# A change to a kernel

A Trainium2 kernel in raw Bass. Each change is traced through the code before it is run; then its result is given, and at the end why.

## The inputs

The reference program's inputs, by name, type and shape:

~~~text
L0_attn_x: float32 [16, 256, 128]
L0_attn_wq: float32 [128, 128]
L0_attn_bq: float32 [128]
L0_attn_wk: float32 [128, 128]
L0_attn_bk: float32 [128]
L0_attn_wv: float32 [128, 128]
L0_attn_bv: float32 [128]
L0_attn_wo: float32 [128, 128]
L0_attn_bo: float32 [128]
L0_attn_wi1: float32 [64, 128]
L0_attn_bi1: float32 [64]
L0_attn_wi2: float32 [1, 64]
L0_attn_bi2: float32 [1]
L0_ffn_wg: float32 [128, 8]
L0_ffn_w1: float32 [8, 128, 256]
L0_ffn_w3: float32 [8, 128, 256]
L0_ffn_w2: float32 [8, 256, 128]
L1_attn_w_qkv: float32 [128, 3072]
L1_attn_w_out: float32 [1024, 128]
L1_ffn_gate_w: float32 [8, 128]
L1_ffn_w_up: float32 [8, 256, 128]
L1_ffn_w_down: float32 [8, 128, 256]
L1_ffn_expert_bias: float32 [8]
L2_attn_Wq: float32 [128, 128]
L2_attn_Wk: float32 [128, 128]
L2_attn_Wv: float32 [128, 128]
L2_attn_Wqkv: float32 [384, 128]
L2_attn_bqkv: float32 [384]
L2_attn_Wop: float32 [32, 128]
L2_attn_W2: float32 [1, 32]
L2_attn_b2: float32 [1]
L2_ffn_w1_w: float32 [512, 128]
L2_ffn_w1_s: float32 [512]
L2_ffn_w2_w: float32 [512, 128]
L2_ffn_w2_s: float32 [512]
L2_ffn_h1_w: float32 [512, 512]
L2_ffn_h1_s: float32 [512]
L2_ffn_h2_w: float32 [512, 512]
L2_ffn_h2_s: float32 [512]
L2_ffn_w3_w: float32 [128, 512]
L2_ffn_w3_s: float32 [128]
L3_attn_Wq: float32 [128, 1024]
L3_attn_Wk: float32 [128, 1024]
L3_attn_Wv: float32 [128, 1024]
L3_attn_Wo: float32 [1024, 128]
L3_attn_bo: float32 [128]
L3_ffn_kernel: float32 [128, 128]
L3_ffn_bias: float32 [128]
L3_ffn_a: float32 [128, 16]
L3_ffn_b: float32 [16, 128]
~~~

## The kernel

This version passes the check below. Parts that the changes do not touch are left out, as marked.

~~~python
import numpy as np
import concourse.bass as bass
from concourse import mybir
from contextlib import ExitStack
B, S, D = 16, 256, 128
TILES = B * S // 128
PASSES = B // 2
H0, HD0 = 16, 8
KEEP = int(S * 0.3)
E0, CAP, HID0 = 8, 512, 256
ROW = D + E0
HEADS, HD = 16, 64
E1, HID1 = 8, 256
# ... lines 14 to 36 left out
def width(pack):
    return sum(n for _, n in PACKS[pack])
# ... lines 39 to 48 left out
def program(nc, ins, out):
    F32, BF16, U32, I32 = mybir.dt.float32, mybir.dt.bfloat16, mybir.dt.uint32, mybir.dt.int32
    ALU, ACT, AX = mybir.AluOpType, mybir.ActivationFunctionType, mybir.AxisListType.X
    ctx = ExitStack()
    with ctx:
        address = {}
        def sb(name, cols, dt=F32):
            made = ctx.enter_context(nc.sbuf_tensor(name, [128, cols], dt))
            if dt == F32:
                address[name] = nc.sbuf_base - 4 * cols
            return made
        def rounded(name, array, start, *shape):
            n = int(np.prod(shape))
            v = nc.alloc_sbuf_tensor_at(name, [128, n], mybir.dt.float32r, offset=address[array] + 4 * start, align_bytes=4)[:, :]
            return v.rearrange("p (a b) -> p a b", b=shape[1]) if len(shape) == 2 else v
# ... lines 64 to 73 left out
        def sem(name):
            return ctx.enter_context(nc.semaphore(name))
        def views(region, pack):
            got, at = {}, 0
            for name, n in PACKS[pack]:
                got[name] = region[:, at:at + n]
                at += n
            return got
        x_t = sb("x_sb", (TILES + 4) * D)
        x_sb = x_t[:, :].rearrange("p (t d) -> p t d", d=D)
        regions = {p: sb("w_" + p, width(p)) for p in ("const", "l0", "f0", "l1", "l2")}
        regions["l3"] = regions["f0"]
        W = {p: views(regions[p], p) for p in ("const", "l0", "f0", "l1", "l2", "l3")}
        qk_t = sb("qk", 4 * HEADS * HD)
        qk_raw = {"qk1": qk_t[:, 0:2 * HEADS * HD], "qk3": qk_t[:, 2 * HEADS * HD:]}
        mask1, mask3 = sb("mask1", 384, BF16), sb("mask3", 384, BF16)
# ... lines 90 to 95 stand in the diff
        C = W["const"]
        ident = C["ident"]
        top = [0]
        def carve(*shape):
            n = int(np.prod(shape))
            v = work[:, top[0]:top[0] + n]
            top[0] += n
            assert top[0] <= 19000, top[0]
            if len(shape) == 2:
                v = v.rearrange("p (a b) -> p a b", b=shape[1])
            if len(shape) == 3:
                v = v.rearrange("p (a b c) -> p a b c", b=shape[1], c=shape[2])
            return v
# ... lines 109 to 112 left out
        w_in, w_all = {}, {}
        for packs in LOADS:
            for p in packs:
                w_in[p], w_all[p] = (sem("in_" + "_".join(packs)) if p == packs[0] else w_in[packs[0]]), 16 * len(packs)
        phase_end = sem("phase_end")
        weights_split, qk_rest, weights_rest = sem("weights_split"), sem("qk_rest"), sem("weights_rest")
# ... lines 119 to 125 stand in the diff
            eng.drain().then_inc(phase_end, 1)
            eng.wait_ge(phase_end, 4 * n)
        pe_prog, act_prog, dve_prog, pool_prog, sp_prog = [], [], [], [], []
        def arena(region, cols):
            at = [0]
            def take(*shape):
# ... lines 132 to 134 left out
                assert at[0] <= cols, (at[0], cols)
# ... lines 136 to 144 left out
        u32 = lambda ap: ap.bitcast(U32)
        CT = CAP // 128
        ROUNDS = 15
# ... lines 148 to 150 left out
        top[0] = 0
        xn_all = carve(TILES, D)
        scratch_b = top[0]
# ... lines 154 to 163 stand in the diff
        t_bits, cand, kept3, kept, cnt3 = carve(1), carve(3), carve(3), carve(1), carve(3)
        pos, hi = carve(256), carve(256)
        eq8 = carve(256 * CT).bitcast(BF16).rearrange("p (j a c) -> p j a c", a=2, c=CT)
        lo16 = carve(128).bitcast(BF16).rearrange("p (i b e) -> p i b e", b=B, e=E0)
# ... lines 168 to 174 stand in the diff
        in_l2 = arena(regions["l2"], width("l2"))
        PT0 = in_l2(H0, 256)
        vblk = [in_l2(4, 128) for _ in range(3)]
        qT = [in_l2(256) for _ in range(2)]
        in_qk = arena(qk_t, 4 * HEADS * HD)
        in_l1 = arena(regions["l1"], width("l1"))
# ... lines 181 to 183 left out
        st_all, mv_all = in_l1(TILES, 6), in_l1(TILES, 2)
# ... lines 185 to 200 left out
        x_part = [sem(f"x_in{c}") for c in range(4)]
        ident_in = sem("ident_in")
        g_set, d_set, g_stat, g_agg, g_var, g_pow = sem("g_set"), sem("d_set"), sem("g_stat"), sem("g_agg"), sem("g_var"), sem("g_pow")
        g_xn, g_tr, g_xT, g_lg, g_lgT, g_lgn, g_h, g_hd, g_im, g_row = (sem("g_" + n) for n in (
            "normed", "turned", "turned_out", "logits", "logits_out", "logits_turned", "hidden", "hidden_out", "importance", "importance_out"))
        g_sm, g_ex, g_sct, g_bv = sem("g_softmax"), sem("g_exps"), sem("g_scores_turned"), sem("g_bias")
        g_own, g_ownc, g_xnp, g_id = sem("g_own_turned"), sem("g_own_out"), sem("g_normed_pool"), sem("g_ident16")
        a_order = sem("a_order")
        a_sel, a_A, a_qe, a_xse, a_B, a_kse, a_kb, a_va, a_vbe = (sem("a_" + n) for n in (
            "kept", "queries_kept", "queries_out", "kept_out", "values_keys", "keys_out", "key_blocks", "values_out", "value_blocks"))
        a_s, a_sub, a_exp, a_pt, a_pte, a_o, a_nrm, a_out, a_x, a_bias = (sem("a_" + n) for n in (
            "scores", "shifted", "exps", "turned", "turned_out", "heads", "normed", "output", "added", "biased"))
# ... lines 213 to 218 stand in the diff
            xv = ins["x"].rearrange("b (i p) d -> p (b i) d", p=128)
            sp.dma_start(x_sb[:, 0:8, :], xv[:, 0:8, :]).then_inc(x_part[0], 16)
            sp.dma_start(regions["const"][:, 0:128], ins["const"][:, 0:128]).then_inc(ident_in, 16)
            sp.dma_start(x_sb[:, 8:16, :], xv[:, 8:16, :]).then_inc(x_part[1], 16)
            sp.dma_start(regions["l0"][:, :], ins["l0"]).then_inc(w_in["l0"], 16)
            for c in (2, 3):
                sp.dma_start(x_sb[:, 8 * c:8 * c + 8, :], xv[:, 8 * c:8 * c + 8, :]).then_inc(x_part[c], 16)
            sp.dma_start(regions["const"][:, 128:], ins["const"][:, 128:]).then_inc(w_in["const"], 16)
            sp.dma_start(regions["f0"][:, :], ins["f0"]).then_inc(w_in["f0"], 16)
        def sp_rows(sp):
            sp.wait_ge(g_xn, TILES // 4)
            sp.wait_ge(g_xnp, 4)
            sp.dma_start(rows_v[:, :, 0:D], xn_all[:, :, :]).then_inc(rows_out, 16)
            sp.wait_ge(g_sm, 8)
# ... lines 233 to 238 stand in the diff
            pool.memset(x_sb[:, TILES:, :], 0.0).then_inc(g_set, 1)
            pool.wait_ge(g_set, 3)
            for c in range(4):
# ... lines 242 to 244 left out
                for t in range(8 * c + 5, 8 * c + 8):
                    last = pool.tensor_scalar(xn_all[:, t, :], x_sb[:, t, :], mv_all[:, t, 0:1], rstd_all[:, t:t + 1], ALU.subtract, ALU.mult)
# ... lines 247 to 252 left out
            def value_blocks(c):
                pool.wait_ge(a_va, c + 1)
# ... lines 255 to 257 left out
            def biased(c):
                tt = slice(2 * c, 2 * c + 2)
                pool.tensor_tensor(x_sb[:, tt, :], x_sb[:, tt, :], spread(bo_eff.unsqueeze(1), 2, D), ALU.add).then_inc(a_bias, 1)
            pool.wait_ge(w_in["const"], 16)
# ... lines 262 to 264 left out
            pool.wait_ge(g_xn, TILES // 4)
            for t in range(B):
                if t + 1 < B:
# ... lines 268 to 271 left out
            pool.wait_ge(rows_out, 48)
            for e in range(E0):
                if e >= 3:
# ... lines 275 to 280 stand in the diff
                act.wait_ge(g_tr, h + 1)
                act.activation(xnT_all[:, 512 * h:512 * h + 512], PS[h % 2][:, :], ACT.Copy).then_inc(g_xT, 1)
            def hidden_out(k):
# ... lines 284 to 291 left out
            def logits_out(n):
                act.wait_ge(g_lg, n + 1)
                act.activation(lgT[n], PS[2 + n][:, :], ACT.Copy).then_inc(g_lgT, 1)
            act.wait_ge(ident_in, 16)
            act.activation(ident16[:, :], ident, ACT.Copy).then_inc(g_id, 1)
            act.wait_ge(w_in["l0"], 16)
# ... lines 298 to 315 left out
            def queries_kept_out(c):
                act.wait_ge(a_A, c + 1)
                need(act, a_B, c - 1)
                act.activation(xselT[c % 2], PS[7][:, 256:256 + KEEP], ACT.Copy).then_inc(a_xse, 1)
                need(act, a_s, 2 * (c - 1))
                act.activation(qT[c % 2], PS[7][:, 0:256], ACT.Identity, bias=L["bq"]).then_inc(a_qe, 1)
            def keys_out(c):
# ... lines 323 to 326 left out
                act.activation(vals[c % 2][0:KEEP], PS[7][0:KEEP, 0:128], ACT.Copy).then_inc(a_va, 1)
            def exps(c, q):
                w = P0[c % 2][q]
                act.wait_ge(a_sub, 2 * c + q + 1)
                act.activation(w, w, ACT.Exp, scale=float(1 / np.sqrt(HD0))).then_inc(a_exp, 1)
            def turned_out(c, groups):
                for j in groups:
                    act.wait_ge(a_pt, 8 * c + j + 1)
                    if j == 0:
                        need(act, a_o, c)
                    act.activation(PT0[0:KEEP, 2 * j:2 * j + 2, :].rearrange("p c t -> p (c t)"), PS[4 + j % 2][0:KEEP, :], ACT.Copy).then_inc(a_pte, 1)
# ... lines 338 to 341 left out
            for t in range(B):
                if t + 1 < B:
                    queries_kept_out(t + 1)
                if t:
                    turned_out(t - 1, range(0, 4))
                if t:
                    turned_out(t - 1, range(4, 8))
                if t + 1 < B:
# ... lines 350 to 356 stand in the diff
            def link(ins):
                k[0] += 1
                ins.then_inc(a_order, 1)
                dve.wait_ge(a_order, k[0])
            def normed(c):
                dve.wait_ge(g_pow, c + 1)
                for t in range(8 * c, 8 * c + 5):
                    last = dve.tensor_scalar(xn_all[:, t, :], x_sb[:, t, :], mv_all[:, t, 0:1], rstd_all[:, t:t + 1], ALU.subtract, ALU.mult)
# ... lines 365 to 379 left out
            def shifted(c, q):
# ... lines 381 to 383 left out
                dve.tensor_tensor(P0[c % 2][q].rearrange("p (g h) k -> p g h k", h=GROUP), SCORES,
                                  spread(mx0[q].rearrange("p (g h) -> p g h", h=GROUP).unsqueeze(3), 4, GROUP, KEEP), ALU.subtract).then_inc(a_sub, 1)
# ... lines 386 to 397 left out
            def decide(r):
                if r % 2:
                    dve.wait_ge(a_A, (r + 1) // 2 + 2)
                    dve.wait_ge(a_qe, (r + 1) // 2 + 2)
                else:
                    dve.wait_ge(a_B, r // 2 + 2)
                    dve.wait_ge(a_va, r // 2 + 2)
                link(dve.scalar_tensor_tensor(u32(kept3), PS[7][:, 500:503], CAP - 0.5, u32(C["bits"][:, 3 * r:3 * r + 3]), ALU.is_ge, ALU.mult))
                dve.sem_inc(a_dec, 1)
# ... lines 407 to 462 left out
            def heads_normed(c):
                dve.wait_ge(a_o, c + 1)
                need(dve, a_out, c - 1)
                link(dve.reciprocal(rs, PS[6][:, 256:512]))
                dve.tensor_tensor(oT0[c % 2], PS[6][:, 0:256], rs, ALU.mult).then_inc(a_nrm, 1)
            def added(c):
                tt = slice(2 * c, 2 * c + 2)
                dve.wait_ge(a_out, c + 1)
                dve.wait_ge(a_bias, c + 1)
                dve.tensor_tensor(x_sb[:, tt, :], x_sb[:, tt, :], PS[6][:, 256:512].rearrange("p (t d) -> p t d", d=D), ALU.add).then_inc(a_x, 1)
# ... lines 473 to 498 left out
            for n in range(2):
# ... lines 500 to 504 left out
                dve.tensor_tensor(halves(lg_all, n).rearrange("p (g c) e -> p c g e", c=4), logits, spread(mx.unsqueeze(3), 4, 4, E0),
                                  ALU.subtract).then_inc(g_sm, 1)
# ... lines 507 to 509 left out
            dve.tensor_reduce(sm_all, ex_all, AX, ALU.add).then_inc(g_sm, 1)
# ... lines 511 to 518 left out
            for t in range(B):
                shifted(t, 0)
                if t == 0:
                    dve.wait_ge(g_bv, 2)
                    dve.tensor_tensor(bo_eff, PS[6][:, 256:384], L["bo"], ALU.add).then_inc(g_bv, 1)
# ... lines 524 to 547 left out
                if 2 * t < ROUNDS:
                    decide(2 * t)
                if 2 * t + 1 < ROUNDS:
# ... lines 551 to 553 left out
                if OH_FROM <= t < OH_FROM + 4:
                    list_sum(2 * (t - OH_FROM))
                if t == LIST_STEP + 1:
# ... lines 557 to 566 stand in the diff
                pe.wait_ge(g_xn, h + 1)
                need(pe, g_xnp, (h + 1) // 2)
                need(pe, g_xT, h - 1)
                for n in range(4):
                    last = pe.transpose(PS[h % 2][:, n * 128:(n + 1) * 128], xn_all[:, 4 * h + n, :], ident)
                last.then_inc(g_tr, 1)
# ... lines 573 to 597 left out
            def logits_turned(n):
                pe.wait_ge(g_lgT, n + 1)
                pe.wait_ge(g_xT, TILES // 4)
# ... lines 601 to 667 left out
            def weights_turned(c, groups):
                pe.wait_ge(a_exp, 2 * c + 2)
                for j in groups:
                    need(pe, a_pte, 8 * c + j - 1)
                    if c == LIST_STEP + 1 and j == 0:
                        pe.wait_ge(b_pos, 2)
                    for h in range(2):
                        for q in range(2):
                            last = pe.transpose(PS[4 + j % 2][0:KEEP, h * 256 + q * 128:h * 256 + (q + 1) * 128], P0[c % 2][q][:, 2 * j + h, :], ident)
                    last.then_inc(a_pt, 1)
            def heads(c):
                pe.wait_ge(a_pte, 8 * c + 8)
                pe.wait_ge(a_vbe, c + 1)
                need(pe, a_x, c)
                for n, to in ((0, slice(0, 256)), (1, slice(256, 512))):
                    for j in range(4):
                        for g in range(4):
                            d = slice(32 * g, 32 * g + 32)
                            w = vblk[c % 3][0:KEEP, j, d] if n == 0 else C["vsel"][0:KEEP, j * 128 + 32 * g:j * 128 + 32 * g + 32]
                            last = pe.matmul(PS[6][d, to], w, PT0[0:KEEP, GROUP * g + j, :], start=(j == 0), stop=(j == 3), skip_group_check=True)
                last.then_inc(a_o, 1)
            def output(c):
                pe.wait_ge(a_nrm, c + 1)
                for n in range(2):
                    last = pe.matmul(PS[6][:, 256 + n * 128:256 + (n + 1) * 128], oT0[c % 2][:, n * 128:(n + 1) * 128], L["woT"], start=True, stop=True,
                                     skip_group_check=True)
                last.then_inc(a_out, 1)
            pe.wait_ge(ident_in, 16)
            pe.wait_ge(w_in["l0"], 16)
# ... lines 697 to 717 left out
            pe.wait_ge(w_in["const"], 16)
# ... lines 719 to 722 left out
            for t in range(B):
# ... lines 724 to 740 left out
                if t >= 2:
                    output(t - 2)
                if t:
                    weights_turned(t - 1, range(4, 8))
                if t + 1 < B:
                    values_keys(t + 1)
                if t == LIST_STEP + 1:
                    pe.wait_ge(b_list, 3)
                    pe.wait_ge(a_pte, 8 * t - 1)
                    for n in range(2):
                        last = pe.transpose(PS[4][:, n * 128:(n + 1) * 128], cum[:, n * 128:(n + 1) * 128], ident)
# ... lines 752 to 778 stand in the diff
                    dve.wait_ge(b_tr, e - 1)
                for t in range(CT):
# ... lines 781 to 795 stand in the diff
                    dve.wait_ge(b_up, u + 1)
# ... lines 797 to 833 stand in the diff
                    act.wait_ge(b_up, u + 1)
# ... lines 835 to 846 stand in the diff
                    pe.wait_ge(b_xe, e - 1)
# ... lines 848 to 853 stand in the diff
                    pe.wait_ge(b_y, e - 1)
                for t in range(CT):
                    for c in range(2):
# ... lines 857 to 883 stand in the diff
        def attention(name, layer, qk, mask, pack, phase, last_layer):
            L = W[pack]
            moe = not last_layer
            F = lambda n: f"{name}_{n}"
            wide = HEADS * HD
            top[0] = 0
            xnc, st, mv, ve, rstd = carve(2, D), carve(2, 6), carve(2, 2), carve(2), carve(2)
            xnT = [carve(256) for _ in range(2)]
            xn_at = top[0]
            carve(4, 256)
# ... lines 894 to 907 stand in the diff
            pt = [carve(384) for _ in range(4)]
            ot = [carve(HEADS // 2, 256) for _ in range(2)]
            nmx, sm, rc = carve(4, 2), carve(4, 2), carve(4, 2)
            if moe:
# ... lines 912 to 917 stand in the diff
            m_from = 0 if moe else 128
            Q0, Q1 = slice(256, 384), slice(0, 256)
            MISC = []
            for s in STEPS:
                MISC.append((s, "q", s))
                for n, at in ((1, 6), (2, 14)):
                    if s == at:
                        MISC.append((s, "t", n))
# ... lines 926 to 971 left out
            else:
                ln_b, pre_q = sig("biased", 2, 2), sem("pre_q")
            w_hi, w_lo, w_rest = 4 * (layer == 3), 2 * (layer == 3), 2 * (layer == 3)
            def pe_(pe):
# ... lines 976 to 978 left out
                def turn():
                    for t in range(2):
                        mm = pe.transpose(side[:, t * 128:(t + 1) * 128], xnc[:, t, :], ident)
                    return mm
# ... lines 983 to 997 left out
                def output(n):
                    for j in range(HEADS // 2):
                        for t in range(2):
                            mm = pe.matmul(side[:, t * 128:(t + 1) * 128], ot[n][:, j, t * 128:(t + 1) * 128],
                                           L["wout"][:, j * 128:(j + 1) * 128], start=(j == 0 and t == 0),
                                           stop=(moe and j == HEADS // 2 - 1), skip_group_check=True)
                    if last_layer:
                        for t in range(2):
                            mm = pe.matmul(side[:, t * 128:(t + 1) * 128], xnT[n][:, t * 128:(t + 1) * 128], w_eff,
                                           start=False, stop=True, skip_group_check=True)
                    return mm
# ... lines 1009 to 1034 left out
                def step(i, s, least):
# ... lines 1036 to 1075 left out
                    if moe and u >= least:
                        e, p = u % E1, u // E1 % 2
                        if u in (1, NP):
                            pe.wait_ge(weights_rest, w_rest + 2)
# ... lines 1080 to 1099 left out
                turn().then_inc(full_("t"), 1)
                pe.wait_ge(qk_rest, w_lo + 2)
                pe.wait_ge(weights_rest, w_rest + 1)
                for s in range(NP, NP + FIRST):
                    step(-1, s, NP)
                pe.wait_ge(*free(-1, "o", 1))
                pe.sem_inc(full_("o"), 1)
                for i in range(PASSES):
# ... lines 1108 to 1125 stand in the diff
                        for g in (2 * j, 2 * j + 1):
                            act.wait_ge(s_mx.s, s_mx.at(i, g))
                            act.wait_ge(s_t.s, s_t.at(i, g - 4))
# ... lines 1129 to 1132 left out
                    if j >= least:
                        act.wait_ge(s_pv.s, s_pv.at(i, 2 * j + 1))
                        act.wait_ge(*made(i, "o", j // 8 - 2))
                        act.activation(ot[j // 8 % 2][:, j % 8, :], PS[5][:, 0:256], ACT.Copy).then_inc(s_ot.s, 1)
# ... lines 1137 to 1141 left out
                    for at, kind, n in MISC:
# ... lines 1143 to 1145 left out
                        if kind == "q":
                            act.wait_ge(s_f.s, s_f.at(i, 2 * n - 3))
                            act.activation(qp[n % 2], PS[BANK["q"]][:, :], ACT.Copy).then_inc(empty_(kind), 1)
                        if kind == "t":
                            turned_out(n % 2)
                        if kind == "g":
                            act.wait_ge(g_w.s, g_w.at(i, n - 2))
                            act.activation(ex, side[:, 0:2 * E1].rearrange("p (t e) -> p t e", e=E1), ACT.Exp, scale=-1.0).then_inc(empty_(kind), 1)
# ... lines 1154 to 1158 left out
            def dve_(dve):
                k = [0]
                def mark(ins):
                    k[0] += 1
                    ins.then_inc(dv.s, 1)
# ... lines 1164 to 1177 left out
                def normed(tile):
                    for t in range(2):
                        ins = dve.tensor_scalar(xnc[:, t, :], x_sb[:, tile + t, :], mv[:, t, 0:1], rstd[:, t:t + 1], ALU.subtract, ALU.mult)
                    ins.then_inc(ln_x.s, 1)
                def rest(p):
                    dve.tensor_tensor(x_lo[p], xnT[p], x_hi[p].bitcast(F32), ALU.subtract).then_inc(x_s.s, 1)
                if last_layer:
                    dve.wait_ge(w_in[pack], w_all[pack])
# ... lines 1186 to 1191 left out
                    dve.tensor_scalar(w_eff, L["kernel"], scl[:, 1:2], 1.5 * 2 ** 23, ALU.mult, ALU.add).then_inc(pre_q, 1)
                    dve.wait_ge(pre_q, 5)
                    dve.tensor_scalar(w_eff, w_eff, 1.5 * 2 ** 23, -8.0, ALU.subtract, ALU.max).then_inc(pre_q, 1)
                    dve.wait_ge(pre_q, 6)
                    dve.tensor_scalar(w_eff, w_eff, 7.0, scl[:, 0:1], ALU.min, ALU.mult).then_inc(pre_q, 1)
                    dve.tensor_tensor(brow, L["bias"], L["bo"], ALU.add).then_inc(pre_q, 1)
                    dve.wait_ge(pre_q, 8)
# ... lines 1199 to 1209 stand in the diff
                    dve.tensor_tensor(w_eff, w_eff, PS[2][:, 0:128], ALU.add).then_inc(pre_q, 1)
                    dve.wait_ge(pre_q, 9)
                LN = ((0, 10, 4), (1, NP + 2, 6))
                def step(i, s, least):
# ... lines 1214 to 1244 left out
                    for at, kind, n in MISC:
# ... lines 1246 to 1255 left out
                        if kind == "g":
# ... lines 1257 to 1268 left out
                            dve.wait_ge(f_x.s, f_x.at(i, E1 * (n - 1) - 1))
# ... lines 1270 to 1272 left out
                    if moe and u >= least:
                        e, w = u % E1, wt2[u // E1 % 2]
                        dve.wait_ge(f_d.s, f_d.at(i, u))
                        dve.wait_ge(g_w.s, g_w.at(i, u // E1 - 2))
                        dve.wait_ge(f_x.s, f_x.at(i, u - 1))
                        for t in range(2):
                            row_ = x_sb[:, 4 * i + 2 * (u // E1) + t, :]
                            ins = dve.scalar_tensor_tensor(row_, PS[7][:, t * 128:(t + 1) * 128], w[:, t, e:e + 1], row_, ALU.mult, ALU.add)
                        ins.then_inc(f_x.s, 1)
                    for at, kind, n in MISC:
                        if at == s and kind == "o" and not least:
                            dve.wait_ge(*made(i, kind, n))
                            if moe:
                                dve.wait_ge(f_x.s, f_x.at(i, E1 * n + E1 - 1))
# ... lines 1287 to 1289 left out
                            dve.tensor_tensor(x_sb[:, tt, :], x_sb[:, tt, :], side.rearrange("p (t d) -> p t d", d=D),
                                              ALU.add).then_inc(empty_(kind), 1)
# ... lines 1292 to 1301 left out
            def pool_(pool):
                if last_layer:
# ... lines 1304 to 1308 left out
                def bias(tile):
                    tt = bass.ds(tile, 2)
# ... lines 1311 to 1321 stand in the diff
                def step(i, s, least):
                    j = s - 2
                    if j >= least:
                        for g in (2 * j, 2 * j + 1):
                            pool.wait_ge(s_rc.s, s_rc.at(i, g))
                            for q, cols in enumerate((Q0, Q1)):
                                w = pr[g % 4][:, cols]
                                ins = pool.tensor_tensor(w, w, spread(rc[:, g % 4, q:q + 1], w.shape[1]), ALU.mult)
                            ins.then_inc(s_nm.s, 1)
# ... lines 1331 to 1347 left out
            def sp_(sp):
                if layer == 1:
                    sp.wait_ge(phase_end, 4 * (phase - 1))
                    sp.dma_start(regions["l2"][:, :], ins["l2"]).then_inc(w_in["l2"], 16)
                    sp.dma_start(regions["l3"][:, 0:width("l3")], ins["l3"]).then_inc(w_in["l3"], 16)
            pe_prog.append(pe_)
            act_prog.append(act_)
# ... lines 1355 to 1361 stand in the diff
            xnc, st, mv, ve, rstd = carve(4, D), carve(4, 6), carve(4, 2), carve(4), carve(4)
            xnT, qin, rq, qT = carve(512), carve(512), carve(512), carve(512)
            kb = carve(G2, 512)
# ... lines 1365 to 1395 left out
            pre, pre_k = sem("l2_pre"), sem("l2_pre_k")
            def pe_(pe):
                pe.wait_ge(w_in["l2"], w_all["l2"])
                pe.matmul(PS[0][:, 0:1], L["wop"][0:32, :], L["w2c"][0:32, :], start=True, stop=True).then_inc(pre, 1)
                def turn():
                    for t in range(4):
                        mm = pe.transpose(PS[4][:, t * 128:(t + 1) * 128], xnc[:, t, :], ident)
                    mm.then_inc(m_f.s, 1)
# ... lines 1404 to 1407 left out
                with pe.Fori(0, PASSES) as i:
                    def free(n):
                        pe.wait_ge(m_e.s, m_e.at(i, place[n] - 1))
                    def up(c, which=range(2)):
                        if c == 0 and which[0] == 0:
                            pe.wait_ge(f_jg.s, f_jg.at(i, -1))
                        if c >= 2:
                            pe.wait_ge(dv.s, dv.at(i, c - 2))
                        for n in which:
                            mm = pe.matmul(PS[UP_BANKS[c % 2][n]][:, :], L[("w1", "w2")[n]][:, c * 128:(c + 1) * 128], xnT, start=True, stop=True)
                        if which[-1] == 1:
                            mm.then_inc(f_ab.s, 1)
# ... lines 1420 to 1590 left out
            def dve_(dve):
# ... lines 1592 to 1623 left out
                w3 = L["w3"].rearrange("p (c d) -> p c d", d=D)
# ... lines 1625 to 1629 left out
                with dve.Fori(0, PASSES) as i:
# ... lines 1631 to 1636 left out
                    def gated(c):
                        dve.wait_ge(f_s.s, f_s.at(i, c))
                        if c == 0:
                            dve.wait_ge(f_i.s, f_i.at(i, -1))
                        dve.scalar_tensor_tensor(h0[:, c, :], PS[UP_BANKS[c % 2][1]][:, :], L["s2"][:, c:c + 1], sa[c % 2], ALU.mult, ALU.mult).then_inc(dv.s, 1)
                        k[0] += 1
# ... lines 1643 to 1675 left out
                    def turned_out(*which):
                        for n in which:
                            dve.wait_ge(t_f.s, t_f.at(i, n))
                            dve.wait_ge(pv.s, pv.at(i, n - G2))
                            dve.tensor_copy(pt[n % G2], PS[(3, 4)[n % 2]][:, 0:384]).then_inc(t_e.s, 1)
# ... lines 1681 to 1697 left out
                    dve.tensor_tensor(x_sb[:, tt, :], x_sb[:, tt, :], PS[2][:, :].rearrange("p (t d) -> p t d", d=D), ALU.add).then_inc(o_e.s, 1)
                    assert k[0] == dv.n, (k[0], dv.n)
            def pool_(pool):
# ... lines 1701 to 1703 left out
                for n, w in enumerate(("h1", "h2")):
                    pool.wait_ge(pre, PRE - 2)
                    pool.tensor_tensor(lo_w[n], L[w], hi_w[n].bitcast(F32), ALU.subtract).then_inc(pre, 1)
# ... lines 1707 to 1714 left out
            pe_prog.append(pe_)
            act_prog.append(act_)
            dve_prog.append(dve_)
# ... lines 1718 to 1724 stand in the diff
            sp.wait_ge(stored, 16)
        block = ctx.enter_context(nc.Block())
        def run(eng, prog):
# ... lines 1728 to 1731 left out
        def _(sp):
            for phase in sp_prog:
# ... lines 1734 to 1747 left out
def lay_out(a):
# ... lines 1749 to 1763 left out
    be = np.arange(128)
# ... lines 1765 to 1781 left out
    f0 = {k: a["L0_ffn_" + k].transpose(1, 0, 2).reshape(128, -1) for k in ("w1", "w3")}
    f0["w2"] = chunks(a["L0_ffn_w2"].reshape(-1, D))
    l1 = {"wv": a["L1_attn_w_qkv"][:, 2048:], "wout": chunks(a["L1_attn_w_out"]),
# ... lines 1785 to 1794 left out
    qk1 = {"wq": a["L1_attn_w_qkv"][:, :1024], "wk": a["L1_attn_w_qkv"][:, 1024:2048]}
    qk3 = {"wq": a["L3_attn_Wq"], "wk": a["L3_attn_Wk"]}
# ... lines 1797 to 1803 left out
    l3 = {"wv": a["L3_attn_Wv"], "wout": chunks(a["L3_attn_Wo"]), "kernel": a["L3_ffn_kernel"], "bias": rows(a["L3_ffn_bias"]),
# ... lines 1805 to 1811 left out
def kernel(**inputs):
# ... lines 1813 to 1816 left out
    ins = {n: nc.dram_tensor(f"in_{n}", v.shape, mybir.dt.float32, kind="ExternalInput").ap() for n, v in arrays.items()}
# ... lines 1818 to 1821 left out
~~~

## The check

Each version is built for the chip and then run in the instruction-level simulator with its race detector on. The run must end, and the outputs must be finite and agree with the reference within bounds. A version can fail by a data race, a semaphore race, a deadlock, NaN or inf, wrong values, a read of memory that it has not written, or a refusal by the build. The simulator fills memory that was never written with NaN and refuses most reads of bytes that still belong to an earlier tile.

## Change 1, to the kernel above

~~~diff
--- before.py
+++ after.py
@@ -90,6 +90,7 @@
         ident16 = sb("ident16", 128, BF16)
         half, one = sb("minus_half", 32), sb("one", 1)
         fresh = sb("fresh", E1 * HID1)
+        values1 = sb("values1", HEADS * HD)
         work = sb("work", 19000)
         PS_all = ctx.enter_context(nc.psum_tensor("bank", [128, 8 * 512], F32))
         PS = [PS_all[:, 512 * j:512 * (j + 1)] for j in range(8)]
@@ -119,7 +120,8 @@
         stored = sem("stored")
         rows_d = nc.dram_tensor("normed_rows", (B * S, ROW), F32, kind="Internal").ap()
         res_d = nc.dram_tensor("residual", (B * S, D), F32, kind="Internal").ap()
-        rows_v, res_v = (d.rearrange("(t p) c -> p t c", p=128) for d in (rows_d, res_d))
+        acc_d = nc.dram_tensor("even_experts", (B * S, D), F32, kind="Internal").ap()
+        rows_v, res_v, acc_v = (d.rearrange("(t p) c -> p t c", p=128) for d in (rows_d, res_d, acc_d))
         rows_out = sem("rows_out")
         out_v = out.rearrange("b (i p) d -> p (b i) d", p=128)
         def close(eng, n):
@@ -154,10 +156,13 @@
         rows_at = top[0]
         rows_all = carve(TILES * D)
         carve(E0 * CT * ROW - TILES * D)
-        xg = work[:, rows_at:rows_at + E0 * CT * ROW].rearrange("p (t c) -> p t c", c=ROW)
+        xg_cols = work[:, rows_at:rows_at + E0 * CT * ROW]
+        xg = xg_cols.rearrange("p (t c) -> p t c", c=ROW)
+        SPLIT1_AT = 19000 - 2 * HEADS * HD
         xnT_at = top[0]
         xnT_all = carve(TILES * D)
         scT = carve(2, 128)
+        idx = carve(E0 * CT).bitcast(U32)
         scT_f = scT.rearrange("p i t -> p (i t)")
         ones256, eq, gt, cum = carve(256), carve(256), carve(256), carve(256)
         eqn, allow, offs, ngt, total, first = (carve(1) for _ in range(6))
@@ -168,7 +173,6 @@
         lists16 = carve(256 * CT * 2).bitcast(BF16).rearrange("p (j a k w) -> p j a k w", a=2, k=CT, w=2)
         lists_rhs = lists16.rearrange("p (i b e) a k w -> p i b e a (k w)", b=B, e=E0)
         iota16, zero16 = carve(64).bitcast(BF16), carve(64).bitcast(BF16)
-        idx = carve(E0 * CT).bitcast(U32)
         bo_eff = carve(128)
         oh_t = fresh[:, :]
         oh = [fresh[:, n * E0 * 32:(n + 1) * E0 * 32].bitcast(BF16).rearrange("p (e s) -> p e s", s=64) for n in range(OH_BUFS)]
@@ -213,6 +217,7 @@
         a_find, a_dec = sem("a_find"), sem("a_decided")
         b_list, b_oh, b_ohu, b_idx, b_pos = sem("b_list"), sem("b_onehot"), sem("b_onehot_used"), sem("b_idx"), sem("b_pos")
         b_got = [sem(f"b_got{e}") for e in range(3)]
+        b_zero = sem("b_zero")
         def sp_load(sp):
             for s in sigs:
                 sp.sem_inc(s.s, s.n)
@@ -233,6 +238,10 @@
             for n in range(2):
                 sp.dma_start(rows_v.rearrange("p (b i) c -> p i b c", i=2)[:, n, :, D:ROW], sc_nat[:, n, :, :]).then_inc(rows_out, 16)
             sp.wait_ge(rows_out, 48)
+            sp.wait_ge(g_set, 3)
+            for k in range(TILES // 4):
+                sp.dma_start(acc_v[:, 4 * k:4 * k + 4, :], x_sb[:, TILES:, :]).then_inc(b_zero, 16)
+            sp.wait_ge(b_zero, 16 * TILES // 4)
         def pool_layer0(pool):
             pool.memset(half[:, :], -0.5).then_inc(g_set, 1)
             pool.memset(one[:, :], 1.0).then_inc(g_set, 1)
@@ -275,6 +284,7 @@
                     pool.wait_ge(b_got[e % 3], 16 * CT * (e // 3))
                 for t in range(CT):
                     pool.indirect_dma_start(xg[:, CT * e + t, :], None, rows_d, slot(e, t)).then_inc(b_got[e % 3], 16)
+            experts_pool(pool)
         def act_layer0(act):
             L = W["l0"]
             def rows_turned_out(h):
@@ -350,7 +360,7 @@
                     keys_out(t + 1)
                 exps(t, 0)
                 exps(t, 1)
-            turned_out(B - 1, range(8))
+            experts_act(act, turned_out)
         def dve_layer0(dve):
             L = W["l0"]
             k = [0]
@@ -557,10 +567,7 @@
                     list_rows()
                 if OH_FROM <= t < OH_FROM + 4:
                     onehots(2 * (t - OH_FROM) + 1)
-            heads_normed(B - 2)
-            added(B - 2)
-            heads_normed(B - 1)
-            added(B - 1)
+            experts_dve(dve, heads_normed, added)
         def pe_layer0(pe):
             L = W["l0"]
             def turn(h):
@@ -752,27 +759,27 @@
                     last.then_inc(b_pos, 1)
                 if t:
                     heads(t - 1)
-            output(B - 2)
-            weights_turned(B - 1, range(8))
-            heads(B - 1)
-            output(B - 1)
+            experts_pe(pe, weights_turned, heads, output)
         slot = lambda e, t: bass.IndirectOffsetOnAxis(ap=idx[:, CT * e + t:CT * e + t + 1], axis=0)
-        sp_prog.append(sp_load)
-        sp_prog.append(sp_rows)
-        pe_prog.append(pe_layer0)
-        act_prog.append(act_layer0)
-        dve_prog.append(dve_layer0)
-        pool_prog.append(pool_layer0)
         in_xn, in_xnT = arena(work[:, 0:scratch_b], scratch_b), arena(work[:, xnT_at:xnT_at + TILES * D], TILES * D)
         xs = [in_xn(CT, D) for _ in range(2)]
         xeT = [in_xn(512) for _ in range(2)]
         sa = [in_xn(512) for _ in range(2)]
         y = [in_xn(CT, D) for _ in range(2)]
         hh = [in_xnT(2, 512) for _ in range(2)]
-        b_acc, b_added, x_back = sem("b_acc"), sem("b_added"), sem("x_back")
+        acc_back = xg_cols[:, 0:TILES * D]
+        b_acc, x_back, acc_in, x_sum = sem("b_acc"), sem("x_back"), sem("even_experts_in"), sem("x_sum")
+        b_added = [sem("b_added_even"), sem("b_added_odd")]
         b_xs, b_tr, b_xe, b_up, b_sa, b_g, b_dn, b_y = (sem("b_" + n) for n in ("scaled", "turned", "turned_out", "up", "silu", "gated", "down", "y"))
         masks_raw = regions["l2"][:, 0:width("masks")]
-        def dve_ffn0(dve):
+        WIDE = HEADS * HD
+        raw1 = views(qk_raw["qk1"], "qk1")
+        qk_hi1, wv_hi1 = rounded("l1_qk_hi", "work", SPLIT1_AT, 2, WIDE), rounded("l1_wv_hi", "values1", 0, WIDE)
+        qk_lo1, wv_lo1 = rounded("l1_qk_lo", "qk", 0, 2, WIDE), rounded("l1_wv_lo", "w_l1", 0, WIDE)
+        up_hi1, up_lo1 = rounded("l1_up_hi", "fresh", 0, E1 * HID1), rounded("l1_up_lo", "w_l1", 2 * WIDE, E1 * HID1)
+        split1 = qk_hi1, wv_hi1, qk_lo1, wv_lo1, up_hi1, up_lo1
+        L1 = W["l1"]
+        def experts_dve(dve, heads_normed, added):
             def scaled(e):
                 dve.wait_ge(b_got[e % 3], 16 * CT * (e // 3 + 1))
                 if e >= 2:
@@ -781,15 +788,7 @@
                     r = xg[:, CT * e + t, :]
                     last = dve.tensor_scalar(xs[e % 2][:, t, :], r[:, 0:D], r[:, D + e:D + e + 1], None, ALU.mult)
                 last.then_inc(b_xs, 1)
-            def out_(e):
-                dve.wait_ge(b_dn, e + 1)
-                if e >= 2:
-                    dve.wait_ge(b_added, 16 * CT * (e - 1))
-                dve.tensor_copy(y[e % 2].rearrange("p t d -> p (t d)"), PS[6 + e % 2][:, :]).then_inc(b_y, 1)
-            scaled(0)
-            for e in range(E0):
-                if e + 1 < E0:
-                    scaled(e + 1)
+            def gated(e):
                 for c in range(2):
                     u = 2 * e + c
                     dve.wait_ge(b_sa, u + 1)
@@ -797,37 +796,79 @@
                     if e >= 2:
                         dve.wait_ge(b_dn, e - 1)
                     dve.tensor_tensor(hh[e % 2][:, c, :], sa[c], PS[4 + c][:, :], ALU.mult).then_inc(b_g, 1)
-                if e >= 1:
-                    out_(e - 1)
+            def out_(e):
+                dve.wait_ge(b_dn, e + 1)
+                if e >= 2:
+                    dve.wait_ge(b_added[e % 2], 16 * CT * (e // 2))
+                dve.tensor_copy(y[e % 2].rearrange("p t d -> p (t d)"), PS[6 + e % 2][:, :]).then_inc(b_y, 1)
+            dve.wait_ge(a_A, B)
+            heads_normed(B - 2)
+            scaled(0)
+            added(B - 2)
+            scaled(1)
+            heads_normed(B - 1)
+            gated(0)
+            added(B - 1)
+            for e in range(1, E0):
+                if e + 1 < E0:
+                    scaled(e + 1)
+                gated(e)
+                out_(e - 1)
+                if e == 5:
+                    dve.wait_ge(weights_split, 1)
+                    dve.scalar_tensor_tensor(qk_lo1[:, 0, :], raw1["wq"], HD ** -0.5, qk_hi1[:, 0, :].bitcast(F32), ALU.mult, ALU.subtract).then_inc(qk_rest, 1)
+                if e == 6:
+                    dve.wait_ge(weights_split, 2)
+                    dve.tensor_tensor(qk_lo1[:, 1, :], raw1["wk"], qk_hi1[:, 1, :].bitcast(F32), ALU.subtract).then_inc(qk_rest, 1)
+                    dve.wait_ge(weights_split, 3)
+                    dve.tensor_tensor(wv_lo1, L1["wv"], wv_hi1.bitcast(F32), ALU.subtract).then_inc(weights_rest, 1)
             out_(E0 - 1)
-            dve.wait_ge(x_back, 64)
-        def pool_ffn0(pool):
-            pool.wait_ge(b_acc, 16)
+            dve.wait_ge(weights_split, 4)
+            dve.tensor_tensor(up_lo1, L1["up"], up_hi1.bitcast(F32), ALU.subtract).then_inc(weights_rest, 1)
+            dve.wait_ge(acc_in, 16)
+            for c in (0, 1, 2):
+                dve.wait_ge(x_back, 16 * (c + 1))
+                dve.tensor_tensor(x_sb[:, 8 * c:8 * c + 8, :], x_sb[:, 8 * c:8 * c + 8, :],
+                                  acc_back[:, 1024 * c:1024 * c + 1024].rearrange("p (t d) -> p t d", d=D), ALU.add).then_inc(x_sum, 1)
+            dve.wait_ge(x_sum, 3)
+        def experts_pool(pool):
+            pool.wait_ge(b_zero, 16 * TILES // 4)
             for e in range(E0):
+                if e == 1:
+                    pool.wait_ge(b_acc, 16)
                 pool.wait_ge(b_y, e + 1)
-                if e:
-                    pool.wait_ge(b_added, 16 * CT * e)
+                if e >= 2:
+                    pool.wait_ge(b_added[e % 2], 16 * CT * (e // 2))
                 for t in range(CT):
-                    pool.indirect_dma_start(res_d, slot(e, t), y[e % 2][:, t, :], None, compute_op=ALU.add).then_inc(b_added, 16)
+                    pool.indirect_dma_start(res_d if e % 2 else acc_d, slot(e, t), y[e % 2][:, t, :], None, compute_op=ALU.add).then_inc(b_added[e % 2], 16)
+            pool.wait_ge(acc_in, 16)
+            pool.wait_ge(x_back, 64)
+            pool.tensor_tensor(x_sb[:, 24:32, :], x_sb[:, 24:32, :], acc_back[:, 3072:4096].rearrange("p (t d) -> p t d", d=D), ALU.add)
         def sp_ffn0(sp):
-            sp.wait_ge(phase_end, 4)
+            sp.wait_ge(a_x, B)
             sp.dma_start(res_v, x_sb[:, 0:TILES, :]).then_inc(b_acc, 16)
+            sp.dma_start(qk_raw["qk1"], ins["qk1"]).then_inc(w_in["qk1"], 16)
             sp.dma_start(regions["l1"][:, :], ins["l1"]).then_inc(w_in["l1"], 16)
             sp.dma_start(masks_raw, ins["masks"]).then_inc(w_in["masks"], 16)
-            for qk in ("qk1", "qk3"):
-                sp.dma_start(qk_raw[qk], ins[qk]).then_inc(w_in[qk], 16)
-            sp.wait_ge(b_added, 16 * CT * E0)
+            sp.dma_start(qk_raw["qk3"], ins["qk3"]).then_inc(w_in["qk3"], 16)
+            sp.wait_ge(b_xs, E0)
+            sp.wait_ge(b_added[0], 16 * CT * E0 // 2)
+            sp.dma_start(acc_back.rearrange("p (t d) -> p t d", d=D), acc_v).then_inc(acc_in, 16)
+            sp.wait_ge(b_added[1], 16 * CT * E0 // 2)
+            sp.wait_ge(b_acc, 16)
             for c in range(4):
                 sp.dma_start(x_sb[:, 8 * c:8 * c + 8, :], res_v[:, 8 * c:8 * c + 8, :]).then_inc(x_back, 16)
-        def act_ffn0(act):
+        def experts_act(act, turned_out):
             def evac(e):
                 act.wait_ge(b_tr, e + 1)
                 if e >= 2:
                     act.wait_ge(b_up, 2 * e - 2)
                 act.activation(xeT[e % 2], PS[e % 2][:, :], ACT.Copy).then_inc(b_xe, 1)
             evac(0)
+            turned_out(B - 1, range(8))
+            evac(1)
             for e in range(E0):
-                if e + 1 < E0:
+                if 0 < e and e + 1 < E0:
                     evac(e + 1)
                 for c in range(2):
                     u = 2 * e + c
@@ -835,12 +876,20 @@
                     if u >= 2:
                         act.wait_ge(b_g, u - 1)
                     act.activation(sa[c], PS[2 + c][:, :], ACT.Silu).then_inc(b_sa, 1)
+                if e == 4:
+                    act.wait_ge(w_in["qk1"], w_all["qk1"])
+                    act.activation(qk_hi1[:, 0, :], raw1["wq"], ACT.Copy, scale=HD ** -0.5).then_inc(weights_split, 1)
+                if e == 5:
+                    act.activation(qk_hi1[:, 1, :], raw1["wk"], ACT.Copy).then_inc(weights_split, 1)
+                if e == 6:
+                    act.wait_ge(w_in["l1"], w_all["l1"])
+                    act.activation(wv_hi1, L1["wv"], ACT.Copy).then_inc(weights_split, 1)
+            act.activation(up_hi1, L1["up"], ACT.Copy).then_inc(weights_split, 1)
             act.wait_ge(w_in["masks"], w_all["masks"])
             for mask, m in ((mask1, "m1"), (mask3, "m3")):
                 act.activation(mask[:, :], views(masks_raw, "masks")[m], ACT.Copy)
-        def pe_ffn0(pe):
+        def experts_pe(pe, weights_turned, heads, output):
             F = W["f0"]
-            pe.wait_ge(w_in["f0"], w_all["f0"])
             def turn(e):
                 pe.wait_ge(b_xs, e + 1)
                 if e >= 2:
@@ -848,6 +897,16 @@
                 for t in range(CT):
                     last = pe.transpose(PS[e % 2][:, t * 128:(t + 1) * 128], xs[e % 2][:, t, :], ident)
                 last.then_inc(b_tr, 1)
+            def up(e):
+                pe.wait_ge(b_xe, e + 1)
+                for c in range(2):
+                    u = 2 * e + c
+                    if u >= 2:
+                        pe.wait_ge(b_sa, u - 1)
+                        pe.wait_ge(b_g, u - 1)
+                    at = e * HID0 + c * 128
+                    pe.matmul(PS[2 + c][:, :], F["w1"][:, at:at + 128], xeT[e % 2], start=True, stop=True)
+                    pe.matmul(PS[4 + c][:, :], F["w3"][:, at:at + 128], xeT[e % 2], start=True, stop=True).then_inc(b_up, 1)
             def down(e):
                 pe.wait_ge(b_g, 2 * e + 2)
                 if e >= 2:
@@ -857,27 +916,32 @@
                         last = pe.matmul(PS[6 + e % 2][:, t * 128:(t + 1) * 128], hh[e % 2][:, c, t * 128:(t + 1) * 128],
                                          F["w2"][:, (2 * e + c) * D:(2 * e + c + 1) * D], start=(c == 0), stop=(c == 1))
                 last.then_inc(b_dn, 1)
+            output(B - 2)
+            pe.wait_ge(a_sub, 2 * B)
             turn(0)
-            for e in range(E0):
+            weights_turned(B - 1, range(8))
+            heads(B - 1)
+            turn(1)
+            pe.wait_ge(w_in["f0"], w_all["f0"])
+            up(0)
+            output(B - 1)
+            pe.wait_ge(a_va, B)
+            pe.wait_ge(a_dec, ROUNDS + 10)
+            for e in range(1, E0):
                 if e + 1 < E0:
                     turn(e + 1)
-                pe.wait_ge(b_xe, e + 1)
-                for c in range(2):
-                    u = 2 * e + c
-                    if u >= 2:
-                        pe.wait_ge(b_sa, u - 1)
-                        pe.wait_ge(b_g, u - 1)
-                    at = e * HID0 + c * 128
-                    pe.matmul(PS[2 + c][:, :], F["w1"][:, at:at + 128], xeT[e % 2], start=True, stop=True)
-                    pe.matmul(PS[4 + c][:, :], F["w3"][:, at:at + 128], xeT[e % 2], start=True, stop=True).then_inc(b_up, 1)
-                if e >= 1:
-                    down(e - 1)
+                up(e)
+                if e == 1:
+                    pe.wait_ge(a_x, B)
+                down(e - 1)
             down(E0 - 1)
-        pe_prog.append(pe_ffn0)
-        act_prog.append(act_ffn0)
-        dve_prog.append(dve_ffn0)
-        pool_prog.append(pool_ffn0)
+        sp_prog.append(sp_load)
+        sp_prog.append(sp_rows)
         sp_prog.append(sp_ffn0)
+        pe_prog.append(pe_layer0)
+        act_prog.append(act_layer0)
+        dve_prog.append(dve_layer0)
+        pool_prog.append(pool_layer0)
         NH, NP = 2 * HEADS, HEADS
         FIRST = 5
         STEPS = range(FIRST, NP + FIRST)
@@ -894,14 +958,11 @@
             x_hi, x_lo = ([rounded(F(f"{part}_{p}"), "work", xn_at + (2 * n + p) * 256, 256) for p in range(2)]
                           for n, part in enumerate(("xn_hi", "xn_lo")))
             raw = views(qk_raw[qk], qk)
-            home = "w_l1" if moe else "w_f0"
-            spare = ("w_f0", width("l3")) if moe else ("w_l1", 0)
-            qk_hi = rounded(F("qk_hi"), spare[0], spare[1], 2, wide)
-            wv_hi = rounded(F("wv_hi"), spare[0], spare[1] + 2 * wide, wide)
-            qk_lo = rounded(F("qk_lo"), "qk", 0 if moe else 2 * wide, 2, wide)
-            wv_lo = rounded(F("wv_lo"), home, 0, wide)
             if moe:
-                up_hi, up_lo = rounded(F("up_hi"), "fresh", 0, E1 * HID1), rounded(F("up_lo"), home, 2 * wide, E1 * HID1)
+                qk_hi, wv_hi, qk_lo, wv_lo, up_hi, up_lo = split1
+            else:
+                qk_hi, wv_hi = rounded(F("qk_hi"), "w_l1", 0, 2, wide), rounded(F("wv_hi"), "w_l1", 2 * wide, wide)
+                qk_lo, wv_lo = rounded(F("qk_lo"), "qk", 2 * wide, 2, wide), rounded(F("wv_lo"), "w_f0", 0, wide)
             v_sb = [carve(2, wide) for _ in range(2)]
             qp = [carve(512) for _ in range(2)]
             pr = [carve(384) for _ in range(4)]
@@ -912,6 +973,7 @@
                 h1, h2 = [carve(512) for _ in range(2)], [carve(512) for _ in range(2)]
                 ex, sg, bi, wt2 = carve(2, E1), carve(2, E1), carve(2, E1), [carve(2, E1) for _ in range(2)]
                 cgt, ceq, rk = carve(2, E1 * E1), carve(2, E1 * E1), carve(2, E1)
+                assert top[0] <= SPLIT1_AT
             else:
                 w_eff, brow = carve(128), carve(128)
                 qmax, scl = carve(2), carve(4)
@@ -1108,18 +1170,17 @@
                     for s in STEPS:
                         step(i, s, 0)
             def act_(act):
-                act.wait_ge(w_in[qk], w_all[qk])
-                act.activation(qk_hi[:, 0, :], raw["wq"], ACT.Copy, scale=HD ** -0.5).then_inc(weights_split, 1)
-                act.activation(qk_hi[:, 1, :], raw["wk"], ACT.Copy).then_inc(weights_split, 1)
-                act.wait_ge(w_in[pack], w_all[pack])
-                act.activation(wv_hi, L["wv"], ACT.Copy).then_inc(weights_split, 1)
+                if last_layer:
+                    act.wait_ge(w_in[qk], w_all[qk])
+                    act.activation(qk_hi[:, 0, :], raw["wq"], ACT.Copy, scale=HD ** -0.5).then_inc(weights_split, 1)
+                    act.activation(qk_hi[:, 1, :], raw["wk"], ACT.Copy).then_inc(weights_split, 1)
+                    act.wait_ge(w_in[pack], w_all[pack])
+                    act.activation(wv_hi, L["wv"], ACT.Copy).then_inc(weights_split, 1)
                 def turned_out(p):
                     act.activation(xnT[p], side, ACT.Copy)
                     act.activation(x_hi[p], side, ACT.Copy).then_inc(empty_("t"), 1)
                 act.wait_ge(*turned0)
                 turned_out(0)
-                if moe:
-                    act.activation(up_hi, L["up"], ACT.Copy).then_inc(weights_split, 1)
                 def step(i, s, least):
                     j = s - 2
                     if j >= least:
@@ -1199,11 +1260,13 @@
                 stats(None, 0)
                 moments()
                 variance(None)
-                dve.wait_ge(weights_split, w_hi + 2)
-                dve.scalar_tensor_tensor(qk_lo[:, 0, :], raw["wq"], HD ** -0.5, qk_hi[:, 0, :].bitcast(F32), ALU.mult, ALU.subtract).then_inc(qk_rest, 1)
+                if last_layer:
+                    dve.wait_ge(weights_split, w_hi + 2)
+                    dve.scalar_tensor_tensor(qk_lo[:, 0, :], raw["wq"], HD ** -0.5, qk_hi[:, 0, :].bitcast(F32), ALU.mult, ALU.subtract).then_inc(qk_rest, 1)
                 dve.wait_ge(ln_p.s, ln_p.before(0))
                 normed(0)
-                dve.tensor_tensor(qk_lo[:, 1, :], raw["wk"], qk_hi[:, 1, :].bitcast(F32), ALU.subtract).then_inc(qk_rest, 1)
+                if last_layer:
+                    dve.tensor_tensor(qk_lo[:, 1, :], raw["wk"], qk_hi[:, 1, :].bitcast(F32), ALU.subtract).then_inc(qk_rest, 1)
                 dve.wait_ge(*taken0)
                 rest(0)
                 if last_layer:
@@ -1311,11 +1374,9 @@
                     return pool.tensor_tensor(x_sb[:, tt, :], x_sb[:, tt, :], spread(brow.unsqueeze(1), 2, D), ALU.add)
                 pool.wait_ge(ln_v.s, ln_v.before(0))
                 power().then_inc(ln_p.s, 1)
-                pool.wait_ge(weights_split, w_hi + 3)
-                pool.tensor_tensor(wv_lo, L["wv"], wv_hi.bitcast(F32), ALU.subtract).then_inc(weights_rest, 1)
-                if moe:
-                    pool.wait_ge(weights_split, w_hi + 4)
-                    pool.tensor_tensor(up_lo, L["up"], up_hi.bitcast(F32), ALU.subtract).then_inc(weights_rest, 1)
+                if last_layer:
+                    pool.wait_ge(weights_split, w_hi + 3)
+                    pool.tensor_tensor(wv_lo, L["wv"], wv_hi.bitcast(F32), ALU.subtract).then_inc(weights_rest, 1)
                 if last_layer:
                     pool.wait_ge(ln_x.s, ln_x.before(0))
                     bias(0).then_inc(ln_b.s, 1)
@@ -1355,7 +1416,7 @@
             dve_prog.append(dve_)
             pool_prog.append(pool_)
             sp_prog.append(sp_)
-        attention("l1", 1, "qk1", mask1, "l1", 3, False)
+        attention("l1", 1, "qk1", mask1, "l1", 2, False)
         def layer2():
             L = W["l2"]
             top[0] = 0
@@ -1718,7 +1779,7 @@
             pool_prog.append(pool_)
         h0_late = regions["l1"][:, 0:C2 * 512].rearrange("p (c t) -> p c t", t=512)
         layer2()
-        attention("l3", 3, "qk3", mask3, "l3", 5, True)
+        attention("l3", 3, "qk3", mask3, "l3", 4, True)
         def sp_store(sp):
             sp.wait_ge(phase_end, 4 * (len(pe_prog)))
             sp.dma_start(out_v, x_sb[:, 0:TILES, :]).then_inc(stored, 16)
~~~

### Trace

1. Hunks in order.
- `values1`: 1024 fp32 columns.
- `acc_d`/`acc_v`: DRAM accumulator for the even experts.
- `xg_cols`, `SPLIT1_AT` = 19000 − 2048 = 16952; `idx` carved earlier.
- `b_zero`; `sp_rows` writes zeros to `acc_d`.
- Tails of the layer 0 programs call `experts_*`, so the expert phase merges with attention; SP programs are registered later.
- `b_added` becomes two semaphores; new `acc_in`, `x_sum`; `split1` aliases.
- `experts_dve/pool/act/pe`: interleaving with the last attention steps, layer 1 weight splits, final sum from `acc_back` and `x_back`.
- `attention`: split code only for the last layer; phases 3 and 5 become 2 and 4.

2. Space in `work`. `xn_all` 0–4096, `xg` 4352 columns to 8448, `xnT_all` to 12544, `scT` to 12800, `idx` to 12832, four 256s to 13856, six to 13862, eleven to 13873, `pos`/`hi` to 14385, `eq8` to 15409, `lo16` to 15537, `lists16` to 17585, `iota16`/`zero16` to 17713, `bo_eff` to 17841. This is under 19000. `qk_hi1` begins at 16952, above `idx`, which the scatters still read. `lists16` and `bo_eff` lie under it; does their last read precede the ACT write at `e == 4`? `biased` reads `bo_eff`, then `a_bias`, `added`, `a_x`, and PE's `pe.wait_ge(a_x, B)` at `e == 1` precedes the later `b_up` that ACT waits for. Ordered. The whole SBUF total cannot be formed, since the pack widths are left out; growth is 4 KiB.

3. Zeroing. `x_sb[:, TILES:, :]` is four tiles, and eight DMAs cover 32 tiles. `sp.wait_ge(g_set, 3)` follows the third memset. `b_zero` is waited at 16*32//4 = 128 = 8*16, the full total, by SP and by Pool. Only the total is used, so in-flight sharing does no harm.

4. Is `xs[0]`, which overlays `xn_all`, written too early? `dve.wait_ge(a_A, B)` comes before `scaled(0)`, covering PE's kept-query reads; the row DMA finished before `pool.wait_ge(rows_out, 48)`, ahead of the gathers and so of `b_got`. `hh` overlays `xnT_all`; further layer 0 users of that array stand in left-out lines. Among printed ones, none reads it late.

5. Does the new interleaving deadlock? DVE: `heads_normed(14)`, `scaled(0)`, `added(14)`, `scaled(1)`, `heads_normed(15)`, `gated(0)`, `added(15)`. PE: `output(14)` needs `a_nrm` 15; `turn(0)` needs `b_xs` 1; `heads(15)` needs `added(14)`; `turn(1)` needs `b_xs` 2; `up(0)` needs `b_xe` 1; `output(15)` needs `a_nrm` 16. ACT: `evac(0)`, `turned_out(15)`, `evac(1)`, then SiLU 0. `turn(0)` stands before `weights_turned(15)`, so `evac(0)` is served; `evac(1)` is served by `turn(1)`, whose `scaled(1)` needs only gathers and `added(14)`. `gated(0)` needs SiLU 0 and 1, from `up(0)`, which precedes `output(15)`. No cycle.

6. Middle and last trips. e=1: PE `turn(2)`, `up(1)` needs `b_g` 2 (from `gated(0)`), `down(0)` needs `b_g` 2; DVE `scaled(2)`, `gated(1)`, `out_(0)`. e=5 has the same pattern, and e=7 has no `turn`. `a_dec` at `ROUNDS + 10` depends on increments partly left out; not judged.

7. PSUM. Banks 0 and 1 are taken by `turn` after `pe.wait_ge(a_sub, 2 * B)`; banks 2–5 by `up(0)` after `heads(15)`, which waited `a_pte` 128, so ACT has left banks 4 and 5. Bank 6 is taken by `down(0)` after `a_x` 16. Bank 7, by `down(1)`, comes after `a_va` 16 and the `a_dec` wait. Closed on the printed lines.

8. Scatters. Expert 0 adds into `acc_d`, expert 1 into `res_d` after `b_acc` 16. Expert 2 waits `b_added[0]` ≥ 64, expert 3 `b_added[1]` ≥ 64, expert 6 `b_added[0]` ≥ 192. Per parity every previous increment is required, so each wait is a full total. This also respects the Trainium skill on DMA, that accumulates on the same bytes need the earlier one's completion.

9. Splits. ACT raises `weights_split` 1 to 4 (q, k, value, up); DVE waits 1, 2, 3, 4 and raises `qk_rest` twice and `weights_rest` twice, as the layer 1 PE expects. `qk_lo1` and `wv_lo1` are written element for element over their sources. The loads wait `a_x` B instead of the phase end; the printed users of `qk`, `l1` and `l2` (PT0, `vblk`, `qT`, statistics) are finished by then. The layer 3 offset `w_hi` = 4 still matches.

10. Return of the residual. SP: `sp.wait_ge(b_xs, E0)` protects `xg` before `acc_back` is written; `b_added[0]` is waited at 16*4*8//2 = 256, all four even experts; then `b_added[1]` 256. Next, four DMAs are issued back to back, all `.then_inc(x_back, 16)`, with no wait between them. DVE now does `dve.wait_ge(x_back, 16 * (c + 1))` for c = 0, 1, 2, and then reads and writes `x_sb[:, 8 * c:8 * c + 8, :]`. The removed line was `dve.wait_ge(x_back, 64)`, a full total.

11. Does `x_back` ≥ 16 mean that chunk 0 has landed? Each DMA gives up to 16 separate +1 steps from its engines. With chunks 0 and 1 in flight, ten steps of chunk 0 and six of chunk 1 already make 16. The Trainium skill page on DMA says exactly this: when two DMAs in flight share a semaphore, the wait can pass before the earlier one has landed, and completion is not FIFO per issuing queue. Is there any other line ordering chunk 0? `acc_in` belongs to the accumulator load, and `x_sum` comes after. Nothing closes it: waits 16, 32 and 48 can each be met by different increments. Elsewhere separate semaphores are used for such partial arrivals, as in `x_part[c]`, or totals are waited for, as in `b_zero`.

12. The Pool's share waits 64, the total, and is sound. `dve.wait_ge(x_sum, 3)` counts DVE's own increments.

13. Weighing. Layout, banks, scatters, splits and the wait order close on printed lines. The waits on `x_back` at 16, 32 and 48 do not: four in-flight DMAs feed one counter, so which increments satisfy each wait is undetermined. The same lines also let DVE touch `x_sb` tiles under a DMA write, but the defect is in the wait itself, which a race detector sees as ambiguous increments. The forecast is a semaphore race at the first `x_back` wait, with a data race on `x_sb` as the second reading.

Verdict before the run: it fails with a semaphore race (chance of passing: 9 in 100).

### Result

The version failed with a semaphore race.

~~~text
SemaphoreRace: DVE (I-20989) waits for semaphore $173 x_back >= 16, which can be met by SP (I-168) (incremented it to 16) and also by SP (I-171) (incremented it to 64): on hardware the wait may pass after either.
~~~

## Trying a fix

Step 11 found it: I-168 is the chunk 0 load reaching 16, I-171 the fourth load reaching 64, and $173 is `x_back`, awaited by DVE at 16. Each chunk needs its own counter; `x_part[c]`, already 16 from `sp_load`, serves at 32.

~~~diff
--- before.py
+++ after.py
@@ -769,5 +769,5 @@
         hh = [in_xnT(2, 512) for _ in range(2)]
         acc_back = xg_cols[:, 0:TILES * D]
-        b_acc, x_back, acc_in, x_sum = sem("b_acc"), sem("x_back"), sem("even_experts_in"), sem("x_sum")
+        b_acc, acc_in, x_sum = sem("b_acc"), sem("even_experts_in"), sem("x_sum")
         b_added = [sem("b_added_even"), sem("b_added_odd")]
         b_xs, b_tr, b_xe, b_up, b_sa, b_g, b_dn, b_y = (sem("b_" + n) for n in ("scaled", "turned", "turned_out", "up", "silu", "gated", "down", "y"))
@@ -828,5 +828,5 @@
             dve.wait_ge(acc_in, 16)
             for c in (0, 1, 2):
-                dve.wait_ge(x_back, 16 * (c + 1))
+                dve.wait_ge(x_part[c], 32)
                 dve.tensor_tensor(x_sb[:, 8 * c:8 * c + 8, :], x_sb[:, 8 * c:8 * c + 8, :],
                                   acc_back[:, 1024 * c:1024 * c + 1024].rearrange("p (t d) -> p t d", d=D), ALU.add).then_inc(x_sum, 1)
@@ -843,5 +843,5 @@
                     pool.indirect_dma_start(res_d if e % 2 else acc_d, slot(e, t), y[e % 2][:, t, :], None, compute_op=ALU.add).then_inc(b_added[e % 2], 16)
             pool.wait_ge(acc_in, 16)
-            pool.wait_ge(x_back, 64)
+            pool.wait_ge(x_part[3], 32)
             pool.tensor_tensor(x_sb[:, 24:32, :], x_sb[:, 24:32, :], acc_back[:, 3072:4096].rearrange("p (t d) -> p t d", d=D), ALU.add)
         def sp_ffn0(sp):
@@ -858,5 +858,5 @@
             sp.wait_ge(b_acc, 16)
             for c in range(4):
-                sp.dma_start(x_sb[:, 8 * c:8 * c + 8, :], res_v[:, 8 * c:8 * c + 8, :]).then_inc(x_back, 16)
+                sp.dma_start(x_sb[:, 8 * c:8 * c + 8, :], res_v[:, 8 * c:8 * c + 8, :]).then_inc(x_part[c], 16)
         def experts_act(act, turned_out):
             def evac(e):
~~~

Each `x_part[c]` gets 16 from the first load and 16 from the return, so 32 admits only both. The layer 0 waits at 16 stand in left-out lines, but the return follows `b_xs`, `a_x` and the scatters, so it is likely ordered after them. Pool touches only chunk 3. No semaphore or space is added. A second fault hidden behind the early stop, in the merged phase or later layers, is the main risk. Chance of passing: 83 in 100.

The patched version passed the check.

The run confirms that one counter per chunk closes the race, and it bears out the guess about the left-out layer 0 waits at 16, in the simulator; the patched version was not run on a chip. The patch cures the fault and gives up nothing: the four loads stay in flight together. "Each chunk needs its own counter" is too strong: a wait on SP between the loads would also do.

## Why change 1 failed

The deciding rule is the Trainium skill's DMA page: the up to 16 engines of a DMA finish independently, so a partial total over DMAs in flight on one semaphore can be reached before the earlier one has landed. Before the change DVE waited for all four loads. A chip would be exposed as well: DVE could add stale bytes, or have its sum overwritten by the late load (not run on a chip).

The trace in hindsight. The forecast was right, by the true cause: steps 10 and 11 decided it. Step 2 was incomplete rather than false: `lists16` (15537–17585) and `bo_eff` (to 17841) do lie partly or wholly under `qk_hi1`, which begins at 16952, but so do `iota16` and `zero16` (to 17713), which its question left out, and its "Ordered" was argued for `bo_eff` alone. The patched version, unchanged there, settles that overlap, the interleaving of step 5 and the scatters of step 8 for the simulator only. Steps 4, 6, 7 and 9 rested partly on left-out lines, so "Closed on the printed lines" in step 7, and the same claim in step 13, said too much: the pack widths, the last reads of `lists16`, the banks of `SCORES` and part of the increments of `a_dec` are not printed. Step 8 also takes it that the four scatters of one expert, between which no wait stands, name different rows; the lines that fill `idx` are left out. Step 13's data race on `x_sb` has the same cause and goes with the repair.

To carry over. When a wait takes a partial total of a semaphore that several DMAs raise, check that each DMA has its own semaphore, or that each DMA beyond that total is issued only after that total has been waited for.
